# Ordering between the layer-norm statistics steps on the vector engine, in the opening pass and at the end of attention

A Trainium2 kernel in raw Bass, reviewed for correctness before it was run.

## The reference

~~~python
import numpy as np
import jax
import jax.numpy as jnp
def _softmax(x, axis=-1):
    return jax.nn.softmax(x, axis=axis)
def _gelu(x):
    return jax.nn.gelu(x, approximate=True)
def _silu(x):
    return jax.nn.silu(x)
def _sigmoid(x):
    return jax.nn.sigmoid(x)
def _layernorm(x, axis=-1, eps=1e-05):
    m = jnp.mean(x, axis=axis, keepdims=True)
    v = jnp.var(x, axis=axis, keepdims=True)
    return (x - m) / jnp.sqrt(v + eps)
def _scatter_add(tgt, idx, src, axis=0):
    return tgt.at[idx].add(src)
def _segment_sum(src, seg, n):
    return jax.ops.segment_sum(src, seg, n)
kernel_name = 'mk_macaron_d1_jaxref_r4_709d52'
def setup_inputs(seed: int=0):
    np.random.seed(seed)
    _w = jnp.asarray
    def _L0_attn_setup():
        import jax, jax.numpy as jnp
        import numpy as np
        HIDDEN = 512
        NUM_HEADS = 6
        HEAD_V = 128
        VALUE_DIM = NUM_HEADS * HEAD_V
        CONV_K = 4
        PHASE_BASE = 10000.0
        EPS = 1e-05
        def _causal_depthwise_conv(x, w):
            B, T, C = x.shape
            K = w.shape[1]
            xp = jnp.pad(x, ((0, 0), (K - 1, 0), (0, 0)))
            y = jnp.zeros_like(x)
            for j in range(K):
                y = y + xp[:, j:j + T, :] * w[:, j]
            return y
        def _rotate(x, ang):
            cos = jnp.cos(ang)
            sin = jnp.sin(ang)
            xe = x[..., ::2]
            xo = x[..., 1::2]
            ye = xe * cos - xo * sin
            yo = xo * cos + xe * sin
            return jnp.stack([ye, yo], axis=-1).reshape(x.shape)
        def _forward(hidden_states, Wq, Wk, Wv, Wa, Wb, Wg, Wo, conv_q, conv_k, conv_v, rms_w):
            B, T, _ = hidden_states.shape
            H, D = (NUM_HEADS, HEAD_V)
            inv_freq = 1.0 / PHASE_BASE ** (jnp.arange(0, D, 2, dtype=jnp.float32) / D)
            q = _causal_depthwise_conv(hidden_states @ Wq, conv_q).reshape(B, T, H, D)
            k = _causal_depthwise_conv(hidden_states @ Wk, conv_k).reshape(B, T, H, D)
            v = _causal_depthwise_conv(hidden_states @ Wv, conv_v).reshape(B, T, H, D)
            theta = q[..., ::2] * inv_freq
            psi = k[..., ::2] * inv_freq
            phi = theta - jnp.concatenate([jnp.zeros_like(theta[:, :1]), theta[:, :-1]], axis=1)
            alpha = jax.nn.sigmoid(hidden_states @ Wa)
            beta = jax.nn.sigmoid(hidden_states @ Wb)
            tm = lambda a: jnp.moveaxis(a, 1, 0)
            xs = (tm(theta), tm(psi), tm(phi), tm(v), tm(alpha), tm(beta))
            def step(state, inp):
                th, ps, ph, vt, at, bt = inp
                retained = _rotate(state, ph) * at[..., None]
                write = _rotate(vt, ps)
                new_state = retained + bt[..., None] * write
                out_t = _rotate(new_state, -th)
                return (new_state, out_t)
            state0 = jnp.zeros((B, H, D), hidden_states.dtype)
            _, out = jax.lax.scan(step, state0, xs)
            out = jnp.moveaxis(out, 0, 1)
            g = (hidden_states @ Wg).reshape(B, T, H, D)
            rms = jax.lax.rsqrt(jnp.mean(jnp.square(out), axis=-1, keepdims=True) + EPS)
            o = out * rms * rms_w * jax.nn.silu(g)
            return o.reshape(B, T, VALUE_DIM) @ Wo
        key = jax.random.key(seed)
        ks = jax.random.split(key, 12)
        s = 0.02
        return {'hidden_states': jax.random.normal(ks[0], (2, 512, HIDDEN), jnp.float32), 'Wq': jax.random.normal(ks[1], (HIDDEN, VALUE_DIM), jnp.float32) * s, 'Wk': jax.random.normal(ks[2], (HIDDEN, VALUE_DIM), jnp.float32) * s, 'Wv': jax.random.normal(ks[3], (HIDDEN, VALUE_DIM), jnp.float32) * s, 'Wa': jax.random.normal(ks[4], (HIDDEN, NUM_HEADS), jnp.float32) * s, 'Wb': jax.random.normal(ks[5], (HIDDEN, NUM_HEADS), jnp.float32) * s, 'Wg': jax.random.normal(ks[6], (HIDDEN, VALUE_DIM), jnp.float32) * s, 'Wo': jax.random.normal(ks[7], (VALUE_DIM, HIDDEN), jnp.float32) * s, 'conv_q': jax.random.normal(ks[8], (VALUE_DIM, CONV_K), jnp.float32) * s, 'conv_k': jax.random.normal(ks[9], (VALUE_DIM, CONV_K), jnp.float32) * s, 'conv_v': jax.random.normal(ks[10], (VALUE_DIM, CONV_K), jnp.float32) * s, 'rms_w': jnp.ones((HEAD_V,), jnp.float32)}
    _L0_attn_in = _L0_attn_setup()
    def _L0_ffn_setup():
        import jax, jax.numpy as jnp
        import numpy as np
        E, TOP_K, D, H = (8, 2, 512, 352)
        B, S = (2, 512)
        key = jax.random.key(seed)
        ks = jax.random.split(key, 8)
        x = jax.random.normal(ks[0], (B, S, D), dtype=jnp.float32)
        gate_w = jax.random.normal(ks[1], (E, D), dtype=jnp.float32) * (1.0 / np.sqrt(D))
        gate_b = jax.random.normal(ks[2], (E,), dtype=jnp.float32) * 0.01
        bias = jnp.zeros((E,), dtype=jnp.float32)
        w1 = jax.random.normal(ks[3], (E, H, D), dtype=jnp.float32) * (1.0 / np.sqrt(D))
        b1 = jax.random.normal(ks[4], (E, H), dtype=jnp.float32) * 0.01
        w2 = jax.random.normal(ks[5], (E, D, H), dtype=jnp.float32) * (1.0 / np.sqrt(H))
        b2 = jax.random.normal(ks[6], (E, D), dtype=jnp.float32) * 0.01
        return {'x': x, 'gate_w': gate_w, 'gate_b': gate_b, 'bias': bias, 'w1': w1, 'b1': b1, 'w2': w2, 'b2': b2}
    _L0_ffn_in = _L0_ffn_setup()
    _d = {'L0_attn_hidden_states': _L0_attn_in['hidden_states'], 'L0_attn_Wq': _L0_attn_in['Wq'], 'L0_attn_Wk': _L0_attn_in['Wk'], 'L0_attn_Wv': _L0_attn_in['Wv'], 'L0_attn_Wa': _L0_attn_in['Wa'], 'L0_attn_Wb': _L0_attn_in['Wb'], 'L0_attn_Wg': _L0_attn_in['Wg'], 'L0_attn_Wo': _L0_attn_in['Wo'], 'L0_attn_conv_q': _L0_attn_in['conv_q'], 'L0_attn_conv_k': _L0_attn_in['conv_k'], 'L0_attn_conv_v': _L0_attn_in['conv_v'], 'L0_attn_rms_w': _L0_attn_in['rms_w'], 'L0_ffn_gate_w': _L0_ffn_in['gate_w'], 'L0_ffn_gate_b': _L0_ffn_in['gate_b'], 'L0_ffn_bias': _L0_ffn_in['bias'], 'L0_ffn_w1': _L0_ffn_in['w1'], 'L0_ffn_b1': _L0_ffn_in['b1'], 'L0_ffn_w2': _L0_ffn_in['w2'], 'L0_ffn_b2': _L0_ffn_in['b2']}
    _x0 = _d['L0_attn_hidden_states']
    _d['L0_attn_hidden_states'] = jax.random.normal(jax.random.fold_in(jax.random.key(seed), 1), (1, 2048, 512), dtype=_x0.dtype)
    del _x0
    return _d
def reference(L0_attn_hidden_states, L0_attn_Wq, L0_attn_Wk, L0_attn_Wv, L0_attn_Wa, L0_attn_Wb, L0_attn_Wg, L0_attn_Wo, L0_attn_conv_q, L0_attn_conv_k, L0_attn_conv_v, L0_attn_rms_w, L0_ffn_gate_w, L0_ffn_gate_b, L0_ffn_bias, L0_ffn_w1, L0_ffn_b1, L0_ffn_w2, L0_ffn_b2):
    def _L0_attn_ref(hidden_states, Wq, Wk, Wv, Wa, Wb, Wg, Wo, conv_q, conv_k, conv_v, rms_w):
        import jax, jax.numpy as jnp
        import numpy as np
        HIDDEN = 512
        NUM_HEADS = 6
        HEAD_V = 128
        VALUE_DIM = NUM_HEADS * HEAD_V
        CONV_K = 4
        PHASE_BASE = 10000.0
        EPS = 1e-05
        def _causal_depthwise_conv(x, w):
            B, T, C = x.shape
            K = w.shape[1]
            xp = jnp.pad(x, ((0, 0), (K - 1, 0), (0, 0)))
            y = jnp.zeros_like(x)
            for j in range(K):
                y = y + xp[:, j:j + T, :] * w[:, j]
            return y
        def _rotate(x, ang):
            cos = jnp.cos(ang)
            sin = jnp.sin(ang)
            xe = x[..., ::2]
            xo = x[..., 1::2]
            ye = xe * cos - xo * sin
            yo = xo * cos + xe * sin
            return jnp.stack([ye, yo], axis=-1).reshape(x.shape)
        def _forward(hidden_states, Wq, Wk, Wv, Wa, Wb, Wg, Wo, conv_q, conv_k, conv_v, rms_w):
            B, T, _ = hidden_states.shape
            H, D = (NUM_HEADS, HEAD_V)
            inv_freq = 1.0 / PHASE_BASE ** (jnp.arange(0, D, 2, dtype=jnp.float32) / D)
            q = _causal_depthwise_conv(hidden_states @ Wq, conv_q).reshape(B, T, H, D)
            k = _causal_depthwise_conv(hidden_states @ Wk, conv_k).reshape(B, T, H, D)
            v = _causal_depthwise_conv(hidden_states @ Wv, conv_v).reshape(B, T, H, D)
            theta = q[..., ::2] * inv_freq
            psi = k[..., ::2] * inv_freq
            phi = theta - jnp.concatenate([jnp.zeros_like(theta[:, :1]), theta[:, :-1]], axis=1)
            alpha = jax.nn.sigmoid(hidden_states @ Wa)
            beta = jax.nn.sigmoid(hidden_states @ Wb)
            tm = lambda a: jnp.moveaxis(a, 1, 0)
            xs = (tm(theta), tm(psi), tm(phi), tm(v), tm(alpha), tm(beta))
            def step(state, inp):
                th, ps, ph, vt, at, bt = inp
                retained = _rotate(state, ph) * at[..., None]
                write = _rotate(vt, ps)
                new_state = retained + bt[..., None] * write
                out_t = _rotate(new_state, -th)
                return (new_state, out_t)
            state0 = jnp.zeros((B, H, D), hidden_states.dtype)
            _, out = jax.lax.scan(step, state0, xs)
            out = jnp.moveaxis(out, 0, 1)
            g = (hidden_states @ Wg).reshape(B, T, H, D)
            rms = jax.lax.rsqrt(jnp.mean(jnp.square(out), axis=-1, keepdims=True) + EPS)
            o = out * rms * rms_w * jax.nn.silu(g)
            return o.reshape(B, T, VALUE_DIM) @ Wo
        return _forward(hidden_states, Wq, Wk, Wv, Wa, Wb, Wg, Wo, conv_q, conv_k, conv_v, rms_w)
    def _L0_ffn_ref(x, gate_w, gate_b, bias, w1, b1, w2, b2):
        import jax, jax.numpy as jnp
        import numpy as np
        E, TOP_K, D, H = (8, 2, 512, 352)
        B, S = (2, 512)
        b, s, d = x.shape
        xf = x.reshape(-1, d)
        scores = xf @ gate_w.T + gate_b + bias
        top_scores, top_idx = jax.lax.top_k(scores, TOP_K)
        gates = jax.nn.softmax(top_scores, axis=-1)
        comb = jnp.sum(jax.nn.one_hot(top_idx, E, dtype=gates.dtype) * gates[..., None], axis=1)
        h = jax.nn.silu(jnp.einsum('td,ehd->teh', xf, w1) + b1)
        y = jnp.einsum('teh,edh->ted', h, w2) + b2
        out = jnp.einsum('ted,te->td', y, comb)
        return out.reshape(b, s, d)
    x = L0_attn_hidden_states
    x = x + 0.5 * _L0_ffn_ref(_layernorm(x, axis=-1), L0_ffn_gate_w, L0_ffn_gate_b, L0_ffn_bias, L0_ffn_w1, L0_ffn_b1, L0_ffn_w2, L0_ffn_b2)
    x = x + _L0_attn_ref(_layernorm(x, axis=-1), L0_attn_Wq, L0_attn_Wk, L0_attn_Wv, L0_attn_Wa, L0_attn_Wb, L0_attn_Wg, L0_attn_Wo, L0_attn_conv_q, L0_attn_conv_k, L0_attn_conv_v, L0_attn_rms_w)
    x = x + 0.5 * _L0_ffn_ref(_layernorm(x, axis=-1), L0_ffn_gate_w, L0_ffn_gate_b, L0_ffn_bias, L0_ffn_w1, L0_ffn_b1, L0_ffn_w2, L0_ffn_b2)
    return x
_drawn_inputs = setup_inputs
def setup_inputs(seed=0):
    import zlib
    import numpy as np
    out = dict(_drawn_inputs(seed))
    spreads = {'L0_attn_rms_w': (1.0, 0.2), 'L0_ffn_bias': (0.0, 0.1)}
    factors = {'L0_attn_Wq': 8.0,
     'L0_attn_Wk': 8.0,
     'L0_attn_Wa': 2.897,
     'L0_attn_conv_q': 8.0,
     'L0_attn_conv_k': 8.0,
     'L0_ffn_gate_b': 2.91,
     'L0_ffn_b1': 7.018,
     'L0_ffn_b2': 5.062}
    for name, (base, spread) in spreads.items():
        noise = np.random.default_rng([zlib.crc32(name.encode()), seed]).standard_normal(out[name].shape)
        drawn = base * np.exp(spread * noise) if base else spread * noise
        out[name] = jnp.asarray(drawn.astype(out[name].dtype))
    for name, factor in factors.items():
        out[name] = (out[name] * factor).astype(out[name].dtype)
    return out
~~~

## The kernel before

This version failed with a data race:

~~~text
RaceCondition: Single-core race (core 0)
WRITE(mv) without proper synchronization with prior op READ(mv) which is DVE instruction #16, but this WRITE is only synchronized with DVE instructions through #15.
Prior Instruction I-8179 : DVE TensorScalarPtr wait:S[c_pvar]>=1 out=[dt.float32@rstd_set+4:[[32, 128], [1, 4]]] in=[dt.float32@mv_set:[[8, 128], [2, 4]], -0.5, dt.float32@rstd_set:[[32, 128], [1, 4]]] op0=AluOpType.mult reverse0=False op1=AluOpType.mult reverse1=False apply_transpose=False is_tensor_scalar_addr=False is_scalar_tensor_tensor=True is_tensor_tensor_scan=False negate_second_output=False  update:S[s_rstd]++1
Current Instruction I-8180 : DVE TensorTensor out=[dt.float32@mv_set:[[8, 128], [2, 4]]] in=[dt.float32@bst_set+1:[[24, 128], [6, 4]], dt.float32@bst_set+4:[[24, 128], [6, 4]]] op=AluOpType.add  update:S[dve]++1
~~~

Parts that the change does not touch are left out, as marked.

~~~python
from contextlib import ExitStack
import numpy as np
import concourse.bass as bass
from concourse import mybir
F32, F16, I32 = mybir.dt.float32, mybir.dt.float16, mybir.dt.int32
ACT = mybir.ActivationFunctionType
ALU = mybir.AluOpType
AX = mybir.AxisListType.X
P = 128
T, D = 2048, 512
E, HID = 8, 352
NT = T // P
KD = D // P
KH = 3
LAST = HID - 2 * P
SLOT_TILES = (2 * T + E * (P - 1)) // P
FW = KD * HID + KH * D
HEADS = 6
PAIRS = HEADS // 2
KINDS = 6
TAPS = 4
CH = 512
NCH = T // CH
TPC = CH // P
HALO = TAPS - 1
NCOL = PAIRS * KINDS * P
NAB = 2 * HEADS
BLOCK = 1024
PIECES = (KD * NCOL + 2 * PAIRS * D) // BLOCK
OWN = 2
PIECE = BLOCK + NAB
STAGES = 3
WSCALE = 256.0
UNSCALE = 1.0 / WSCALE
EPS = 1e-5
MAGIC = 12582912.0
RSQRT_SEED = float(0x5F3759DF)
PI2 = float(2 * np.pi)
LAST_BANKS = (6, 3, 4, 7)
UNITS = PAIRS * NCH
HI_PAD = SLOT_TILES + 1
GSCALE = 2048.0
BEHIND = 4
PEELED = 4
PAIR = 2 * P
NPAIR = NT // 2
# ... lines 47 to 62 left out
def build(nc, x_in, ffn_w, gate_wT, gate_bias, b1, att_w, conv, rms_w, turns, out):
    ctx = ExitStack()
    with ctx:
        def sb(name, shape, dt=F32):
            return ctx.enter_context(nc.sbuf_tensor(name, shape, dt))
        def sem(name):
            return ctx.enter_context(nc.semaphore(name))
        def dram(name, shape, dt=F32):
            return nc.dram_tensor(name, shape, dt).ap()
# ... lines 72 to 107 left out
        ATT = PIECES * PIECE
        ARENA = 38700
# ... lines 110 to 126 left out
        WEND = E * FW - ATT
# ... lines 128 to 156 left out
        CE, SC, EX = (lay([E, NT]) for _ in range(3))
# ... lines 158 to 208 left out
        bank = [ctx.enter_context(nc.psum_tensor(f"bank{i}", [P, 512], F32)) for i in range(8)]
# ... lines 210 to 233 left out
        g_in = [sem(f"g_in{i}") for i in range(NCH)]
        s_rstd = sem("s_rstd")
        s_xn = sem("s_xn")
        g_out = [sem(f"g_out{i}") for i in range(NCH)]
# ... lines 238 to 790 left out
        def _(act):
# ... lines 792 to 795 left out
            def normalise_row(ph, n):
                g, i = divmod(n, TPC)
                act.wait_ge(s_rstd, NCH * ph + g + 1)
                act.wait_ge(s_xt, NT * ph + n + 1)
                rows = x2_tail[:, i] if ph and g == NCH - 1 else lg[ph][:, g, i]
# ... lines 801 to 1059 left out
        def _(v):
# ... lines 1061 to 1153 left out
                    v.wait_ge(g_out[g], 16 * (ph + 1))
                for k in (0, 1):
                    for half in (0, 1):
                        last = v.tensor_tensor(OHgate[ph][:, k, half * NT:(half + 1) * NT, 0:SLOT_TILES], OHhi[ph][:, k, :, 0:SLOT_TILES],
                                               gpart[:, half, k].unsqueeze(2).to_broadcast([P, NT, SLOT_TILES]), ALU.mult)
                        if k + half < 2:
                            ch(last)
                last.then_inc(s_gates, 1)
                ch.wait()
            def slots(ph):
                o = SLOT_TILES * ph
                def x_low(t, par):
                    v.wait_ge(m_xh, o + t + 1)
                    v.tensor_tensor(xl[:, par], bank[par][:, :], xh[:, par], ALU.subtract).then_inc(m_xl, 1)
                def add_bias(t, par):
                    ev = v.value_load(tile_exp[0:1, bass.ds(t, 1)], min_val=0, max_val=E - 1)
                    v.wait_ge(m_z, o + t + 3)
                    v.wait_ge(m_h, o + t + 1)
                    v.scalar_tensor_tensor(z[:, par], bank[2 + par][:, 0:HID], UNSCALE, b1_bc[:, bass.ds(ev * HID, HID)],
                                           ALU.mult, ALU.add).then_inc(m_zb, 1)
                def h_low(t, par):
                    v.wait_ge(m_hh, o + t + 1)
                    v.tensor_tensor(hl[:, par].rearrange("p a b -> p (a b)"), bank[4 + par][:, 0:KH * P],
                                    hh[:, par].rearrange("p a b -> p (a b)"), ALU.subtract).then_inc(m_hl, 1)
                def y_out(t, j, par):
                    v.wait_ge(m_y, o + t + 3)
                    if not (ph == 0 and isinstance(j, int) and j == 0):
                        v.wait_ge(y_st[par], 16 * ((SLOT_TILES // 2 + 1 - par) * ph + j))
                    v.tensor_scalar(yo[:, par], bank[6 + par][:, :], UNSCALE / GSCALE, slot_gate[:, bass.ds(t, 1)],
                                    ALU.mult, ALU.mult).then_inc(m_yo, 1)
                def piece(q):
                    v.wait_ge(a_hi, q + 1)
                    v.scalar_tensor_tensor(att[:, bass.ds(q, 1), 1, :].rearrange("p a w -> p (a w)"), apiece, WSCALE,
                                           att[:, bass.ds(q, 1), 0, :].rearrange("p a w -> p (a w)"), ALU.mult, ALU.subtract).then_inc(a_lo, 1)
                def step(t, j, par):
                    h_low(t, par)
                    add_bias(t + 1, 1 - par)
                    x_low(t + 2, par)
                    y_out(t, j, par)
                for g in range(NCH):
                    v.wait_ge(g_out[g], 16 * (ph + 1))
                v.memset(hact[:, :, HID:HID + 1], 1.0)
                seq(v.memset(hact[:, :, HID + 1:KH * P], 0.0))
                v.wait_ge(b1_in[ph], 16)
                x_low(0, 0)
                if not ph:
                    split_low(OWN)
                add_bias(0, 0)
                x_low(1, 1)
                v.wait_ge(s_slotg, ph + 1)
                seq(v.tensor_copy(slot_gate[:, :], bank[5][:, KH * P:KH * P + SLOT_TILES]))
                for t in range(2 * PEELED):
                    step(t, t // 2, t % 2)
                    if not ph and OWN + 1 + t < E:
                        split_low(OWN + 1 + t)
                split = PEELED if ph else PEELED + PIECES
                if not ph:
                    with v.Fori(PEELED, split) as j:
                        step(2 * j, j, 0)
                        step(2 * j + 1, j, 1)
                        piece(j - PEELED)
                with v.Fori(split, SLOT_TILES // 2 - 1) as j:
                    step(2 * j, j, 0)
                    step(2 * j + 1, j, 1)
                t = SLOT_TILES - 3
                step(t, t // 2, 0)
                h_low(t + 1, 1)
                add_bias(t + 2, 0)
                y_out(t + 1, t // 2, 1)
                h_low(t + 2, 0)
                y_out(t + 2, t // 2 + 1, 0)
            def variance(rows):
                stats(rows)
                moments()
            def moments():
                a, t1 = nt4[:, 0], nt4[:, 2]
                ch(v.tensor_tensor(mv[:, :, 0], bst[:, :, 1], bst[:, :, 4], ALU.add))
                ch(v.tensor_tensor(mv[:, :, 1], bst[:, :, 1], bst[:, :, 4], ALU.subtract))
                seq(v.tensor_tensor(a, bst[:, :, 2], bst[:, :, 5], ALU.add))
                ch(v.scalar_tensor_tensor(t1, mv[:, :, 1], 0.25, mv[:, :, 1], ALU.mult, ALU.mult))
                seq(v.tensor_scalar(a, a, 1.0 / D, EPS, ALU.mult, ALU.add))
                v.tensor_tensor(a, a, t1, ALU.add).then_inc(c_var, 1)
            def offset(n, par, done):
                v.wait_ge(c_pvar, n + 1)
                v.scalar_tensor_tensor(rstd[:, par, 1], mv[:, :, 0], -0.5, rstd[:, par, 0], ALU.mult, ALU.mult).then_inc(done, 1)
            def first_rows():
                v.wait_ge(cg_in, 16)
                for i in range(TPC):
                    v.wait_ge(yf_in[i], 32)
                    seq(v.tensor_tensor(xgrp[:, i], xgrp[:, i], y_first[:, 0, i], ALU.add))
                    v.tensor_tensor(xgrp[:, i], xgrp[:, i], y_first[:, 1, i], ALU.add).then_inc(c_sum, 1)
                    v.wait_ge(c_sum, i + 1)
            def sigmoids_low(c):
                v.wait_ge(c_sgh, c + 1)
                v.tensor_tensor(sigab[32:32 + NAB], abs_[0:NAB], sigab[0:NAB], ALU.subtract).then_inc(c_sgl, 1)
            def convolve(u, between=None):
                p, par = u % PAIRS, u % 2
                a = ang[:, par]
                def angle_tap(kind, j):
                    seq(v.scalar_tensor_tensor(a, raw[:, p, kind, j:j + CH], cang[:, p, kind, j:j + 1], a, ALU.mult, ALU.add))
                def value_tap(eo, j):
                    return ch(v.scalar_tensor_tensor(vcon[:, par, eo], raw[:, p, 2 + eo, j:j + CH], conv_sb[:, p, 2 + eo, j:j + 1],
                                                     vcon[:, par, eo], ALU.mult, ALU.add))
                v.wait_ge(c_ev, KINDS * u + 2)
                for j in (0, 1, 2):
                    angle_tap(0, j)
                for j in range(TAPS):
                    angle_tap(1, j)
                    if j == 1 and between:
                        between()
                seq(v.tensor_scalar(tmp[:, 1], a, MAGIC, MAGIC, ALU.add, ALU.subtract))
                v.tensor_tensor(a, a, tmp[:, 1], ALU.subtract).then_inc(c_frac, 1)
                v.wait_ge(c_ev, KINDS * u + 4)
                value_tap(0, 0)
                value_tap(1, 0)
                for j in (1, 2):
                    for eo in (0, 1):
                        ch.wait(ch.n - 1)
                        value_tap(eo, j)
                ch.wait()
                v.tensor_copy(raw[:, p, :, 0:HALO], raw[:, p, :, CH:CH + HALO]).then_inc(c_conv, 1)
            def recur(u):
                p, par = u % PAIRS, u % 2
                v.wait_ge(c_trig, u + 1)
                v.wait_ge(c_bc, u + 1)
                if u:
                    v.wait_ge(c_ssq, u)
                ch.wait()
                seq(v.tensor_tensor(spin, bank[3][:, :].unsqueeze(1).to_broadcast([P, 2, CH]), spin, ALU.mult))
                ch(v.tensor_tensor(tmp[:, 0:2], vcon[:, par], spin[:, 1:2].to_broadcast([P, 2, CH]), ALU.mult))
                ch(v.tensor_tensor(tmp[:, 2:4], vcon[:, par], spin[:, 0:1].to_broadcast([P, 2, CH]), ALU.mult))
                ch.wait()
                ch(v.tensor_tensor(tmp[:, 0], tmp[:, 0], tmp[:, 3], ALU.subtract))
                ch(v.tensor_tensor(tmp[:, 1], tmp[:, 1], tmp[:, 2], ALU.add))
                ch.wait(ch.n - 1)
                ch(v.tensor_tensor_scan(res[:, p, 0], bank[4][:, :], tmp[:, 0], carry[:, p, 0:1], ALU.mult, ALU.add))
                ch.wait(ch.n - 1)
                v.tensor_tensor_scan(res[:, p, 1], bank[4][:, :], tmp[:, 1], carry[:, p, 1:2], ALU.mult, ALU.add).then_inc(c_scan, 1)
                v.wait_ge(c_scan, u + 1)
                ch.wait()
                ch(v.tensor_copy(carry[:, p, :], res[:, p, :, CH - 1]))
            def normalise_gate(u, between=None):
                p = u % PAIRS
                v.wait_ge(c_root, u + 1)
                for eo in (0, 1):
                    ch(v.scalar_tensor_tensor(on[:, eo], res[:, p, eo], rms_sb[:, eo:eo + 1], bank[5][:, :], ALU.mult, ALU.mult))
                if between:
                    between()
                v.wait_ge(c_ev, KINDS * (u + 1))
                ch.wait()
                v.tensor_tensor(on, on, sg[:, p], ALU.mult).then_inc(c_gated, 1)
            def add_squares(u):
                v.wait_ge(c_sq, u + 1)
                v.tensor_tensor(sqa, sqs[:, 0], sqs[:, 1], ALU.add).then_inc(c_sqa, 1)
            def gate_low(u):
                c, p = divmod(u, PAIRS)
                v.wait_ge(c_oh, u + 1)
                v.tensor_tensor(ol[c % 2][:, 2 * p:2 * p + 2], on, oh[c % 2][:, 2 * p:2 * p + 2], ALU.subtract).then_inc(c_norm, 1)
            def group_stats(g):
                v.wait_ge(g_in[g], landed(g, 2))
                stats(lg[1][:, g])
            def attention():
                first_rows()
                variance(xgrp)
                offset(NCH, 0, c_rstd)
                sigmoids_low(0)
                convolve(0)
                for u in range(UNITS):
                    c, p = divmod(u, PAIRS)
                    recur(u)
                    if p == 1 and c < NCH - 1:
                        offset(NCH + c + 1, 0, c_rstd)
                    if p == 2 and c < NCH - 1:
                        sigmoids_low(c + 1)
                    if u == UNITS - 1:
                        normalise_gate(u - 1, lambda: add_squares(u))
                        gate_low(u - 1)
                        break
                    if u:
                        normalise_gate(u - 1)
                    add_squares(u)
                    if u == 0:
                        convolve(u + 1)
                    else:
                        convolve(u + 1, lambda: gate_low(u - 1))
                    if p == 0 and c < NCH - 1:
                        v.wait_ge(cy_in[1], 16 * (c + 1))
                        variance(xgrp)
            def attention_end():
                def tail_tile(i):
                    v.wait_ge(c_out, NT - TPC + i + 1)
                    v.scalar_tensor_tensor(x2_tail[:, i], bank[LAST_BANKS[i]][:, :], UNSCALE, xgrp[:, i], ALU.mult, ALU.add).then_inc(c_x2, 1)
                normalise_gate(UNITS - 1)
                gate_low(UNITS - 1)
                group_stats(0)
                moments()
                tail_tile(0)
                tail_tile(1)
                offset(2 * NCH, 0, s_rstd)
                group_stats(1)
                moments()
                tail_tile(2)
                tail_tile(3)
                offset(2 * NCH + 1, 1, s_rstd)
                group_stats(2)
                moments()
                v.wait_ge(c_x2, TPC)
                stats(x2_tail)
                offset(2 * NCH + 2, 2, s_rstd)
                moments()
                offset(2 * NCH + 3, 3, s_rstd)
            for s, n in ((m_xl, 2), (m_zb, 2), (m_hl, 2), (m_yo, 2), (a_lo, 1)):
                v.sem_inc(s, n)
            for i in range(TPC):
                v.wait_ge(x_first[i], 16)
                ch(v.bn_stats(bst[:, i], lg[0][:, 0, i]))
                if i == 1:
                    v.wait_ge(s_gw, 1)
                    v.scalar_tensor_tensor(gw[:, :, :], bank[4][:, 0:E].unsqueeze(1).to_broadcast([P, KD, E]), -1.0 / D,
                                           gw[:, :, :], ALU.mult, ALU.add).then_inc(s_gwc, 1)
            ch.wait()
            moments()
            for g in range(1, NCH):
                v.wait_ge(g_in[g], landed(g, 1))
                stats(lg[0][:, g])
                offset(g - 1, g - 1, s_rstd)
                moments()
            v.wait_ge(consts, 2)
            v.wait_ge(params, 16 * 4)
            seq(v.tensor_tensor(gb[:, 0], gb[:, 0], gb[:, 1], ALU.add))
            offset(NCH - 1, NCH - 1, s_rstd)
            ch(v.tensor_copy(lane16[:, :], lane[:, :]))
            ch(v.tensor_scalar(tokid16[:, 0], tokid[:, :], -float(T), None, ALU.add))
            ch(v.tensor_scalar(tokid16[:, 1], tokid[:, :], -1.0, float(T), ALU.mult, ALU.add))
            for p in range(PAIRS):
                for kind in (0, 1):
                    ch(v.tensor_scalar(cang[:, p, kind], conv_sb[:, p, kind], turns_sb[:, kind:kind + 1], None, ALU.mult))
            ch.wait()
            ch(v.tensor_scalar(c_now[:, :, 0], cang[:, :, 0, TAPS - 1], UNSCALE, None, ALU.mult))
            ch(v.tensor_scalar(c_now[:, :, 1:3], conv_sb[:, :, 2:4, TAPS - 1], UNSCALE, None, ALU.mult))
            for e in range(OWN):
                split_low(e)
            route(0)
            slots(0)
            for par in (0, 1):
                v.wait_ge(y_st[par], 16 * (SLOT_TILES // 2 + 1 - par))
            v.wait_ge(w_save, 16 * E)
            v.memset(raw[:, :, :, 0:HALO], 0.0)
            v.memset(carry, 0.0)
            seq(v.memset(sigab, 0.0))
            attention()
            attention_end()
            route(1)
            slots(1)
            for n in range(NT):
                rows = rows_last[n // TPC][:, n % TPC]
                if n % TPC == 0 and n // TPC < NCH - 1:
                    v.wait_ge(g_in[n // TPC], landed(n // TPC, 3))
                v.wait_ge(yl_in[n], 32)
                seq(v.tensor_tensor(rows, rows, y_last[:, 0, n], ALU.add))
                v.tensor_tensor(rows, rows, y_last[:, 1, n], ALU.add).then_inc(f_sum, 1)
def kernel(**inputs):
    import concourse.bacc as bacc
    from concourse.bass_utils import run_bass_kernel_spmd as run
    def given(name):
        return np.asarray(inputs["L0_" + name])
    w1 = given("ffn_w1").transpose(2, 0, 1).reshape(KD, P, E, HID).transpose(2, 1, 0, 3).reshape(E, P, KD * HID)
    w2 = np.zeros((E, KH * P, D), np.float32)
    w2[:, 0:HID] = given("ffn_w2").transpose(0, 2, 1)
    w2[:, HID] = given("ffn_b2")
    w2 = w2.reshape(E, KH, P, D).transpose(0, 2, 1, 3).reshape(E, P, KH * D)
    def pairs(w, eo):
        return w[:, eo::2].reshape(w.shape[0], PAIRS, 1, P)
    wq, wk, wv, wg = (given("attn_" + n) for n in ("Wq", "Wk", "Wv", "Wg"))
    cols = np.concatenate([pairs(wq, 0), pairs(wk, 0), pairs(wv, 0), pairs(wv, 1), pairs(wg, 0), pairs(wg, 1)], 2)
    ab = np.concatenate([given("attn_Wa"), given("attn_Wb")], 1)
    wo = given("attn_Wo").reshape(PAIRS, P, 2, D).transpose(1, 0, 2, 3)
    blocks = np.concatenate([cols.reshape(KD, P, NCOL).transpose(1, 0, 2).reshape(P, -1), wo.reshape(P, -1)], 1)
    att_w = np.zeros((PIECES, P, PIECE), np.float32)
    att_w[:, :, :BLOCK] = blocks.reshape(P, PIECES, BLOCK).transpose(1, 0, 2)
    att_w[:KD, :, BLOCK:] = ab.reshape(KD, P, NAB)
    cq, ck, cv = (given("attn_conv_" + n).reshape(PAIRS, P, 2, TAPS) for n in "qkv")
    conv = np.stack([cq[:, :, 0], ck[:, :, 0], cv[:, :, 0], cv[:, :, 1]], 2).transpose(1, 0, 2, 3)
    rms = given("attn_rms_w").reshape(64, 2)
    freq = 1.0 / 10000.0 ** (np.arange(0, P, 2, dtype=np.float32) / P)
    turn = np.tile(freq / (2 * np.pi), 2)
    arrays = {
        "x_in": given("attn_hidden_states").reshape(T, D),
        "ffn_w": np.concatenate([w1, w2], 2),
        "gate_wT": given("ffn_gate_w").T,
        "gate_bias": np.stack([given("ffn_gate_b"), given("ffn_bias")]),
        "b1": given("ffn_b1").reshape(E * HID),
        "att_w": att_w,
        "conv": conv,
        "rms_w": np.concatenate([rms, rms]),
        "turns": np.stack([-turn, turn], 1).astype(np.float32),
    }
    arrays = {k: np.ascontiguousarray(a) for k, a in arrays.items()}
    nc = bacc.Bacc("TRN2", target_bir_lowering=False, num_devices=1)
    args = [nc.dram_tensor(k, a.shape, mybir.dt.from_np(a.dtype), kind="ExternalInput").ap() for k, a in arrays.items()]
    out = nc.dram_tensor("out", (T, D), F32, kind="ExternalOutput").ap()
    build(nc, *args, out)
    r = run(nc, [arrays], core_ids=[0])
    return r.results[0]["out"].reshape(1, T, D)
~~~

## The change

The vector engine runs `stats` for the next group of four token tiles before it finishes the previous group's mean offset, so that it does not idle while another engine computes the reciprocal root. The mean and difference live in one buffer, `mv`, which `offset` reads and the next `moments` rewrites. The change makes the vector engine wait on `s_rstd`, which `offset` itself raises, before every such `moments`. This is meant to order the rewrite behind the read without giving up the overlap.

~~~diff
--- before.py
+++ after.py
@@ -1350,17 +1350,20 @@
                 tail_tile(0)
                 tail_tile(1)
                 offset(2 * NCH, 0, s_rstd)
                 group_stats(1)
+                v.wait_ge(s_rstd, NCH + 1)
                 moments()
                 tail_tile(2)
                 tail_tile(3)
                 offset(2 * NCH + 1, 1, s_rstd)
                 group_stats(2)
+                v.wait_ge(s_rstd, NCH + 2)
                 moments()
                 v.wait_ge(c_x2, TPC)
                 stats(x2_tail)
                 offset(2 * NCH + 2, 2, s_rstd)
+                v.wait_ge(s_rstd, NCH + 3)
                 moments()
                 offset(2 * NCH + 3, 3, s_rstd)
             for s, n in ((m_xl, 2), (m_zb, 2), (m_hl, 2), (m_yo, 2), (a_lo, 1)):
                 v.sem_inc(s, n)
@@ -1376,8 +1379,9 @@
             for g in range(1, NCH):
                 v.wait_ge(g_in[g], landed(g, 1))
                 stats(lg[0][:, g])
                 offset(g - 1, g - 1, s_rstd)
+                v.wait_ge(s_rstd, g)
                 moments()
             v.wait_ge(consts, 2)
             v.wait_ge(params, 16 * 4)
             seq(v.tensor_tensor(gb[:, 0], gb[:, 0], gb[:, 1], ALU.add))
~~~

## The check

The check is the build for the chip, then a run in the instruction-level simulator with its race detector on. The run must end, and the outputs must be finite and agree with the reference within bounds. The ways it can end:

A. it passes
B. a data race: two accesses to the same memory (SBUF, PSUM or DRAM) that nothing orders, a PSUM bank conflict among them
C. a semaphore race: a wait that different increments can meet, or an increment or clear that is not ordered with a wait and can change what the wait sees
D. deadlock or hang: instructions wait on each other for ever, whether the build finds the cycle, the simulator stops, or the run times out
E. NaN or inf turns up in an output or on the way
F. wrong values: finite, but they differ from the reference by more than the check allows
G. a read of memory that was never written or still holds another tile's data, or an access out of bounds
H. the build refuses the kernel: no space, an operand or instruction that the hardware rules do not allow, or a check of the builder such as low-precision accumulation
I. the chip stops the program with an error

## The review, before the run

**The reported race.** In the opening loop the order is `stats(lg[0][:, g])`, `offset(g - 1, g - 1, s_rstd)`, `moments()`. The last wait on the vector engine's own chain before `moments` was the one inside `stats`. The detector's "through #15" fits: four `bn_stats`, one `gw` update, six instructions of `moments` and four more `bn_stats` make 15, and `offset` is #16. `offset` reads `mv[:, :, 0]` and `moments` rewrites it. The Trainium skill's VectorE page says the DRAIN on this engine does not make a same-engine read-after-write safe, and the report shows that the detector wants order for this write after a read too, so a wait is a right repair.

**Counts of `s_rstd`.** In the code shown, only `offset(..., s_rstd)` raises it.
- Opening loop: at g = 1, 2, 3 the calls are offsets 0, 1, 2, the values become 1, 2, 3, and the waits are `v.wait_ge(s_rstd, g)`. Each wait needs exactly the increment just issued.
- `offset(NCH - 1, NCH - 1, s_rstd)` makes it 4. Attention's offsets raise `c_rstd` instead.
- `attention_end`: offsets 2·NCH, +1, +2 give 5, 6, 7, matching `NCH + 1`, `NCH + 2`, `NCH + 3`. The last offset gives 8.
- ACT waits for `NCH * ph + g + 1`, at most 8, so its counts still match. A single engine increments in order, so no wait can be met by a foreign increment.

**Deadlock.** Each new wait follows the vector instruction that satisfies it. That `offset` already had to wait for `c_pvar`, so no new cross-engine dependency arises. The same engine already waits on its own semaphores with `c_sum` and `c_scan`.

**Other `moments` sites.**
- `variance(xgrp)` in `attention()` first follows `offset(NCH - 1, ...)` with many `ch.wait()` and `seq` calls between. Of the later ones, that of unit 0 follows `offset(NCH, 0, c_rstd)` and those of units 3 and 6 follow an offset from units 1 and 4, with whole convolutions between.
- The first `moments` of `attention_end` follows the unit-7 offset by several units.
- The second and third were already covered, because `group_stats` comes after the offset and evidently ends in a wait. The fourth, after `stats(x2_tail)` and then `offset`, had the same hole as the opening loop and is now closed.

**`bst`.** The next `stats` overwrites it after `moments` has read it. The last reader is inside `seq(v.tensor_tensor(a, bst[:, :, 2], ...))`, which waits. Safe.

**`nt4[:, 0]` and `nt4[:, 2]`.** The consumer of `c_var` reads `a`. Every later `moments` comes after an `offset` that waited `c_pvar >= n + 1`, so the consumer should be done, provided it signals after its last read. The vector engine's own last write of `a` is followed by a waited `bn_stats` or `seq` before the next rewrite.

**`mv` into `offset`.** Both writes of `mv` are covered by the `seq` on the third instruction of `moments`. `offset` also waits on `c_pvar`, which follows `c_var`.

**`rstd`.** Opening and closing phases use slots 0 to 3. Attention reuses slot 0 once per chunk, after waits on `c_ev` that should imply the earlier chunk was normalised. Phase-1 slot 0 is rewritten after the last attention units. The producer and ACT reader are partly out of view.

**Numerics.** The variance is (M2e + M2o)/512 + 0.25·(me − mo)² + eps, and the offset is −0.5·(me + mo)·rstd. Both are right and untouched by the change.

**Least trust.** The previous run stopped at the write that follows vector instruction 16, so nothing later in that version is shown to have run. The tail of `attention_end` is the place to doubt: `tail_tile` reads banks 6, 3, 4 and 7, and group loads into `lg[1]` and the statistics of `x2_tail` overlap there. `v.wait_ge(c_out, ...)`, `landed(g, 2)` and `v.wait_ge(c_x2, TPC)` order the visible parts, and no missing edge appears.

Chances: A 0.66, B 0.17, C 0.03, D 0.04, E 0.01, F 0.05, G 0.02, H 0.01, I 0.01.

Forecast: A

## The result

The version failed with a data race.

~~~text
RaceCondition: Single-core race (core 0)
WRITE(space) without proper synchronization with prior op READ(space) which is DVE instruction #703, but this WRITE is only synchronized with DVE instructions through #702.
Prior Instruction I-9677 : DVE TensorTensor wait:S[c_oh]>=11 out=[dt.float16@space_set+97280:[[102264, 128], [1, 1024]]] in=[dt.float32@space_set+45568:[[51132, 128], [1, 1024]], dt.float16@space_set+94208:[[102264, 128], [1, 1024]]] op=AluOpType.subtract  update:S[c_norm]++1
Current Instruction I-9679 : DVE TensorScalarPtr wait:S[c_root]>=12 out=[dt.float32@space_set+45568:[[51132, 128], [1, 512]]] in=[dt.float32@space_set+44544:[[51132, 128], [1, 512]], dt.float32@rms_sb_set:[[2, 128], [1, 1]], dt.float32@bank5_set:[[512, 128], [1, 512]]] op0=AluOpType.mult reverse0=False op1=AluOpType.mult reverse1=False apply_transpose=False is_tensor_scalar_addr=False is_scalar_tensor_tensor=True is_tensor_tensor_scan=False negate_second_output=False  update:S[dve]++1
~~~

## The repair

A later version passed the same check. Against the failing version:

~~~diff
--- before.py
+++ after.py
@@ -1337,18 +1337,19 @@
                     else:
                         convolve(u + 1, lambda: gate_low(u - 1))
                     if p == 0 and c < NCH - 1:
                         v.wait_ge(cy_in[1], 16 * (c + 1))
                         variance(xgrp)
             def attention_end():
                 def tail_tile(i):
                     v.wait_ge(c_out, NT - TPC + i + 1)
                     v.scalar_tensor_tensor(x2_tail[:, i], bank[LAST_BANKS[i]][:, :], UNSCALE, xgrp[:, i], ALU.mult, ALU.add).then_inc(c_x2, 1)
+                v.wait_ge(c_norm, UNITS - 1)
                 normalise_gate(UNITS - 1)
                 gate_low(UNITS - 1)
                 group_stats(0)
                 moments()
                 tail_tile(0)
                 tail_tile(1)
                 offset(2 * NCH, 0, s_rstd)
                 group_stats(1)
                 v.wait_ge(s_rstd, NCH + 1)
~~~

## Why

**The fault.** `on` is written by `normalise_gate` and read by `gate_low`, both on the vector engine. With `PAIRS` = 3 and `NCH` = 4, `UNITS` is 12. In the last trip of `attention()` (u = 11) the branch `if u == UNITS - 1:` issues `normalise_gate(u - 1, lambda: add_squares(u))`, then `gate_low(u - 1)`, then `break`. The next vector work is the first call in `attention_end`, `normalise_gate(UNITS - 1)`. So `gate_low(10)` reads `on` and the very next vector operation rewrites `on[:, 0]`.

The tool text matches this. The prior instruction is a subtraction into float16 with `wait:S[c_oh]>=11` and `update:S[c_norm]++1`: `gate_low(10)`, which waits `c_oh` for u + 1 = 11. It reads 1024 float32 elements at 45568, the whole of `on`. The current instruction waits `S[c_root]>=12`, which is u + 1 for u = 11, and writes 512 elements at 45568, that is `on[:, 0]`.

**Why the existing waits do not cover it.** The only wait between the two is `v.wait_ge(c_root, u + 1)`. Of the shown vector code, `add_squares(11)` is what appears to feed that root, and it is issued inside `normalise_gate(10)`, ahead of `gate_low(10)`. So nothing shown makes `c_root` at 12 imply that `gate_low(10)` is done, and the tool's "only synchronized with DVE instructions through #702" shows that it did not. The wait in `gate_low(10)` itself, `c_oh` at 11, reaches back to the multiply `v.tensor_tensor(on, on, sg[:, p], ALU.mult)`. That multiply directly precedes the subtraction in code, so it would be #702, and the subtraction is #703. Nothing reaches #703.

In units 1 to 10 the call is `convolve(u + 1, lambda: gate_low(u - 1))`. The read is issued among the taps, and the later `angle_tap` calls go through `seq`, so a wait on later vector work falls before the next rewrite. The body of `seq` is left out above, but the run reported no race on `on` in those units. The last unit has no next `convolve`, and the wait disappears with it.

**The change under review did not cause this.** The last-unit branch and `normalise_gate(UNITS - 1)` are the same before and after. The earlier version stopped at the write that followed vector instruction #16, so the race at #703 was hidden. The new opening-loop wait did its work, since the `mv` race was no longer reported there. The three new waits in `attention_end` come after the failing instruction and were not reached in this run.

**The repair.** It adds one line, `v.wait_ge(c_norm, UNITS - 1)`, before `normalise_gate(UNITS - 1)`. In the shown code only `gate_low` raises `c_norm`, once for each of units 0 to 10 by then, so the value 11 is reached exactly when `gate_low(10)` completes. This orders the rewrite behind the read itself, so it cures the missing order and does not merely silence the check. It cannot deadlock on its own, because the producer is earlier in the same queue. The later version passed with this line and, as the context of the repair shows for the first of them, with the `s_rstd` waits kept.

**Not settled.** The text does not say what instruction I-9678 is. The code that raises `c_root` and `c_oh` is left out, so the chain behind them is inferred from the names and the tool text. Whether the version would pass without the three `attention_end` waits on `s_rstd` is not run.

## On a chip

This is not settled by anything shown. The Trainium skill's page "VectorE: DVE Perf Modes" reports stale data on the chip for a read after a write by consecutive vector operations with no semaphore, but it measures no write after a read such as this one. If the rewrite did overtake the read, `ol` would take its low part from the wrong unit's `on`.

## The review in hindsight

The review traced `mv`, `bst`, `nt4` and `rstd`, the buffers around the changed lines, and never `on`. It noted that the earlier run had stopped near vector instruction 16 and that later code was unproven, and it named the tail of `attention_end` as the place to doubt. It then spent that doubt on `tail_tile`, `lg[1]` and `x2_tail` and closed with "no missing edge appears". The first two calls in `attention_end`, `normalise_gate(UNITS - 1)` and `gate_low(UNITS - 1)`, were not followed.

It did not check whether the handover from the loop to the tail kept the order of the loop. The code showed a difference before any run: in the loop `gate_low(u - 1)` is issued inside `convolve`, with `seq` taps after it, while the last unit issues it bare, before `break`. Asking which wait lies between that read of `on` and the next write leaves only `c_root`, and `add_squares(u)` is issued before `gate_low(u - 1)`. The visible code was enough to name this pair as ordered by nothing shown; the code that raises `c_root` is left out, so the tool had to confirm it.

The counts of `s_rstd` and the account of the `mv` race were right. B was given 0.17.

## What to carry to other kernels

When a race report is repaired, the detector may have shown only the first unordered pair that it met; every later reuse of a buffer still has to be checked, in the same engine's queue too. Look first at the last trip of a software-pipelined loop and the code after it, where a call that carried the ordering waits can drop out. For each rewrite, find the wait that reaches each earlier reader itself, since a wait on work issued before that reader does not by itself order it.
